# A change to a kernel

A Trainium2 kernel in raw Bass. Each change is traced through the code before it is run; then its result is given, and at the end why.

## The inputs

The reference program's inputs, by name, type and shape:

~~~text
x: float32 [12500, 128]
src: int32 [200000]
dst: int32 [200000]
edge_attr_64: float32 [200000, 64]
L0_gnn_W1: float32 [256, 128]
L0_gnn_b1: float32 [128]
L0_gnn_W2: float32 [128, 1]
L0_gnn_b2: float32 [1]
L0_gnn_Wl: float32 [128, 128]
L0_gnn_bl: float32 [128]
L1_gnn_W1: float32 [320, 128]
L1_gnn_b1: float32 [128]
L1_gnn_ln_g: float32 [128]
L1_gnn_ln_b: float32 [128]
L1_gnn_W2: float32 [128, 128]
L1_gnn_b2: float32 [128]
L1_gnn_gate_w: float32 [64, 1]
L1_gnn_gate_b: float32 [1]
L1_gnn_W_ih: float32 [384, 128]
L1_gnn_b_ih: float32 [384]
L1_gnn_W_hh: float32 [384, 128]
L1_gnn_b_hh: float32 [384]
~~~

## The kernel

This version passes the check below. Parts that the changes do not touch are left out, as marked.

~~~python
from contextlib import ExitStack, contextmanager
import concourse.bass as bass
from concourse import mybir
from concourse.alu_op_type import AluOpType as ALU
ACT = mybir.ActivationFunctionType
F32 = mybir.dt.float32
BF16 = mybir.dt.bfloat16
I32 = mybir.dt.int32
I16 = mybir.dt.int16
P = 128
N = 12500
E = 200000
D = 128
DE = 64
TILES = -(-N // P)
LASTROWS = N - (TILES - 1) * P
CHUNKS = -(-E // P)
BLOCKS = -(-(CHUNKS + TILES - 1) // P)
STEPS = BLOCKS * P
G = 8
R = 4
GROUPS = STEPS // G
BODIES = GROUPS // R
ROW = 2048
KEYROWS = ROW
EP = 125
EC = E // EP
# ... lines 28 to 33 stand in the diff
        ap, engines=(engine,), min_val=0, max_val=most,
        skip_runtime_bounds_check_because="the schedule bounds them")
    return values
# ... lines 37 to 39 left out
    def sem(name):
        held.append(nc.alloc_semaphore(name))
        return held[-1]
# ... lines 43 to 82 left out
    sb = lambda name, shape, dt: ctx.enter_context(nc.sbuf_tensor(name, shape, dt))
    sem = s.sem
# ... lines 85 to 96 left out
    w_in, zeroed, chain = sem("weights_in"), sem("w_zeroed"), sem("w_chain")
    turned, copied, folded, rows_done = sem("w_turned"), sem("w_copied"), sem("w_folded"), sem("rows_done")
# ... lines 99 to 193 left out
    plan, total, at = [], 2, 0
# ... lines 195 to 198 left out
        total, at = total + adds, left
    return plan
def sorted_at():
    _, before, adds, _, left = sort_plan()[-1]
# ... lines 203 to 209 left out
    turned = 0
    for n, (e, before, adds, at, left) in enumerate(sort_plan()):
# ... lines 212 to 244 left out
    turned = 0
    for e, before, adds, at, left in sort_plan():
# ... lines 247 to 258 left out
    turned = 0
    for e, before, adds, at, left in sort_plan():
# ... lines 261 to 267 left out
def prepare_stage(nc, s, ins):
    with ExitStack() as ctx:
        sb = lambda name, shape, dt: ctx.enter_context(nc.sbuf_tensor(name, shape, dt))
        sem = s.sem
# ... lines 272 to 274 left out
        dkey = sb("dkey", [P, EC], I32)
        dst_next = sb("dst_next", [P, EC], I32)
        padkey = sb("padkey", [P, P], I32)
# ... lines 278 to 282 left out
        turn = ctx.enter_context(nc.psum_tensor("turn", [P, 16, P], F32))
        xtp = ctx.enter_context(nc.psum_tensor("xtp", [P, 2, 4, P], F32))
        abp = ctx.enter_context(nc.psum_tensor("abp", [P, 2, 2, 2 * D], F32))
        load_weights, store_weights, turn_weights, fold_weights, clear_weights, beside = weights_work(
            nc, s, ins, ctx, turn)
        edges_in, w_in, x_pad = sem("edges_in"), sem("w_in"), sem("x_pad")
        x_in = [sem(f"x_in{i}") for i in range(4)]
        sort_dve, sort_turn, sort_evac = sem("sort_dve"), sem("sort_turn"), sem("sort_evac")
        dkey_made, keys_out = sem("dkey_made"), sem("keys_out")
# ... lines 292 to 295 left out
        NG = TILES // 2
# ... lines 297 to 299 left out
        with nc.Block() as block:
            @block.sync
            def _(sp):
# ... lines 303 to 324 left out
                load_weights(sp)
# ... lines 326 to 341 stand in the diff
                        load_x(i + 4)
# ... lines 343 to 353 left out
                sp.wait_ge(sort_dve, done)
# ... lines 355 to 361 stand in the diff
                nc.gpsimd.memset(xs[:, (NG - 1) % 4, 1, :], 0.0).then_inc(x_pad, 1)
# ... lines 363 to 438 left out
def regroup_stage(nc, s, ins):
    with ExitStack() as ctx:
        sb = lambda name, shape, dt: ctx.enter_context(nc.sbuf_tensor(name, shape, dt))
        sem = s.sem
# ... lines 443 to 445 left out
        edge, key, features = sb("edge_idx", [P, 1], I32), sb("edge_key_rows", [P, 1], I32), sb("ef_rows", [P, DE], F32)
        turn = ctx.enter_context(nc.psum_tensor("turn_again", [P, 16, P], F32))
# ... lines 448 to 451 left out
        order_out, edge_in, fetched, moved = sem("order_out"), sem("edge_in"), sem("fetched"), sem("moved")
# ... lines 453 to 457 left out
        with nc.Block() as block:
            @block.sync
            def _(sp):
                with sp.If(unsorted(sp, mybir.EngineType.SP)):
# ... lines 462 to 471 left out
                    with sp.Fori(0, CHUNKS - 1) as c:
# ... lines 473 to 476 left out
                        sp.dma_start(s.grouped_features[bass.ds(c * P, P), :], features[:, :]).then_inc(moved, 16)
                        sp.wait_ge(moved, c * 32 + 32)
# ... lines 479 to 485 stand in the diff
            def _(pool):
                with pool.If(unsorted(pool, mybir.EngineType.Pool)):
# ... lines 488 to 532 left out
def schedule_stage(nc, s):
    LAYERS = (0, 1)
    OFFSET = 2048
    with ExitStack() as ctx:
        def sb(name, shape, dt):
            return [ctx.enter_context(nc.sbuf_tensor(f"{name}_{l}", shape, dt)) for l in LAYERS]
        def sem(name):
            return [s.sem(f"{name}_{l}") for l in LAYERS]
        lastkey, ends_i = sb("lastkey", [P, BLOCKS], I32), sb("ends_i", [P, BLOCKS], I32)
        ends, ended = sb("ends", [P, BLOCKS], F32), sb("ended", [P, BLOCKS, TILES + 1], BF16)
        cnt, size, key, last_step, first_step, rank, offset = (
            sb(n, [TILES, w], F32) for n, w in (("cnt", 2), ("size", 1), ("key", 1), ("last_step", 1),
                                                ("first_step", 1), ("rank", 1), ("offset", 1)))
        offset_i, offset_parts = sb("offset_i", [TILES, 1], I32), sb("offset_parts", [TILES, 2], I32)
        key_sq, size_sq, size_row = (sb(n, [TILES, TILES], F32) for n in ("key_sq", "size_sq", "size_row"))
        before, smaller = sb("before", [TILES, TILES], F32), sb("smaller", [TILES, TILES], F32)
# ... lines 549 to 553 left out
        tile_i, order_i = sb("tile_i", [BLOCKS, P], I16), sb("order_i", [1, TILES], I16)
        columns = sb("columns_sb", [P, GROUPS, 2, G], I32)
# ... lines 556 to 561 stand in the diff
        place_in_bank, few_tiles = sb("place_in_bank_sb", [BLOCKS, 16, G], I16), sb("few_tiles_sb", [BLOCKS, 16, 3], I16)
# ... lines 563 to 567 left out
        few = [ctx.enter_context(nc.psum_tensor(f"few_{l}", [P, 512], F32)) for l in LAYERS]
# ... lines 569 to 572 left out
        chunk_turned = few[1][0:BLOCKS, 128:128 + P]
        tile_turned = [few[l][0:BLOCKS, 256:256 + P] for l in LAYERS]
        turned = ctx.enter_context(nc.psum_tensor("keys_turned", [P, 2, 4, P], F32))
# ... lines 576 to 578 left out
        chunk_made, rows_in, tiles_made, made, stored = (
            sem("chunk_made"), sem("rows_in"), sem("tiles_made"), sem("made"), sem("stored"))
        order_made = sem("order_made")
        setup, chunk_copied, chunk_up, edges_made = (
            s.sem("sched_setup"), s.sem("chunk_copied"), s.sem("chunk_up"), s.sem("edges_made"))
# ... lines 584 to 587 left out
        with nc.Block() as block:
            @block.sync
            def _(sp):
                for l, keys in enumerate((s.keys0, s.keys1)):
                    view = keys[0:STEPS, :].rearrange("(p j) e -> p j e", j=BLOCKS)[:, :, P - 1:P]
                    with nc.allow_non_contiguous_dma(reason="one key of each chunk"):
                        sp.dma_start(lastkey[l][:, :].rearrange("p (j a) -> p j a", a=1), view).then_inc(last_in[l], 16)
# ... lines 595 to 600 stand in the diff
                    sp.wait_ge(tiles_made[l], 1)
                    sp.dma_start(s.tile_of[l].rearrange("a (b p) -> (a b) p", p=P), tile_i[l][:, :]).then_inc(stored[l], 16)
# ... lines 603 to 608 left out
                for l in LAYERS:
                    sp.wait_ge(made[l], 1 + len(widths))
                    sp.dma_start(s.columns[l][:, :, :, :], columns[l][:, :, :, :]).then_inc(stored[l], 16)
                    sp.wait_ge(rows_made[l], 2)
# ... lines 613 to 619 stand in the diff
                    pool.wait_ge(chunk_made[l], 1)
                    for b in range(BLOCKS):
# ... lines 622 to 672 left out
            def _(dve):
# ... lines 674 to 750 left out
                for l in LAYERS:
# ... lines 752 to 779 left out
                    dve.tensor_scalar(few_tiles[l][:, :, 2:3], most[l][:, :, :], -1.0, float(TILES + 1),
                                      ALU.mult, ALU.add).then_inc(sides[l], 1)
                for l in LAYERS:
# ... lines 783 to 790 stand in the diff
                        dve.tensor_copy(stepkey[l][:, b * P:e * P],
                                        turned[:, n % 2].rearrange("p k e -> p (k e)")[:, 0:(e - b) * P]
# ... lines 793 to 817 left out
PAIRS = TILES // 2
START0, START1 = 19, 18
# ... lines 820 to 826 stand in the diff
            steps(o * R + q, q, o, most=most)
            nodes(o * R + q, q, o)
    body(0)
    with engine.Fori(1, 4) as o:
        for q in range(R):
            steps(o * R + q, q, o, early=True)
    for o in range(4, THREE // R + 2):
        body(o)
    with engine.Fori(THREE // R + 2, TWO // R) as o:
# ... lines 836 to 843 stand in the diff
def most_tiles(g, most):
    if isinstance(g, int):
        return 0 if g < THREE else 3 if g < TWO else 2
    return most
def pair_at(start, q, o, phase):
# ... lines 849 to 853 left out
# ... lines 854 to 859 stand in the diff
    return not isinstance(g, int) or g >= n
def layer0_stage(nc, s, ins):
    W = D + 1
    LAST = START0 + 4 * (PAIRS - 1) + 15
    with ExitStack() as ctx:
        sb = lambda name, shape, dt: ctx.enter_context(nc.sbuf_tensor(name, shape, dt))
        ps = lambda name, shape, dt: ctx.enter_context(nc.psum_tensor(name, shape, dt))
        sem = s.sem
# ... lines 868 to 879 left out
# ... lines 880 to 885 stand in the diff
        slot = [(k // 3, (k % 3) * W) for k in range(G)]
        w_in, zeroed, steps_in = sem("w2_in"), sem("zeroed"), sem("steps_in")
# ... lines 888 to 890 left out
        hotT_made, pre_made, pre_used, dotted = sem("hotT_made"), sem("pre_made"), sem("pre_used"), sem("dotted")
        sig_made, mask_made, hotw_made = sem("sig_made"), sem("mask_made"), sem("hotw_made")
        scattered, added = sem("scattered_up"), sem("added")
        issue, act_go, sp_go, dve_go = sem("issue"), sem("act_go"), sem("sp_go"), sem("dve_go")
        tile_order = sb("order_row", [1, TILES], I16)
        step_rows = sb("step_rows0", [2, STEPS], I16)
# ... lines 897 to 901 left out
        sums, half, den, has_edges, ka, kx = (
            sb(n, [P, 2, 1], F32) for n in ("sums", "half", "den", "has_edges", "ka", "kx"))
# ... lines 904 to 923 left out
        with nc.Block() as block:
            @block.sync
            def _(sp):
# ... lines 927 to 930 left out
                def load_spread(g, q):
                    row = s.place_rows[0].rearrange("s e -> (s e)").rearrange("(a n) -> a n", a=1)
                    sp.dma_start(spread[q][:, :], row[:, bass.ds(g * (G * P), G * P)].to_broadcast([P, G * P])
                                 ).then_inc(spread_in[q], 16)
# ... lines 935 to 960 left out
                with nc.allow_non_contiguous_dma(reason="a row for every partition"):
                    sp.dma_start(w2[:, :], ins["L0_gnn_W2"].rearrange("d a -> a d").to_broadcast([P, D])
                                 ).then_inc(w_in, 16)
                    sp.dma_start(b2[:, :], ins["L0_gnn_b2"].rearrange("(a d) -> a d", a=1).to_broadcast([P, 1])
                                 ).then_inc(w_in, 16)
                sp.dma_start(wl[:, :], ins["L0_gnn_Wl"]).then_inc(w_in, 16)
# ... lines 967 to 972 stand in the diff
                    sp.wait_ge(hotT_made, (o - 1) * R + q + 1)
                    sp.sem_inc(sp_go, 1)
                    load_spread(g, q)
                    sp.wait_ge(hotw_made, (o - 1) * (2 * R) + 2 * q + 2)
                    sp.sem_inc(sp_go, 1)
# ... lines 978 to 983 stand in the diff
# ... lines 984 to 1004 left out
                    if i is not None:
# ... lines 1006 to 1012 stand in the diff
# ... lines 1013 to 1036 left out
            def _(pe):
# ... lines 1038 to 1040 left out
                def steps(g, q, o, early=False, most=0):
                    if has(g, 0):
                        par = q % 2
                        tiles = load_values(nc, mybir.EngineType.PE, tile_of[0:1, bass.ds(g * G, G)], TILES - 1)
                    folds = most_tiles(g - 1, most) if has(g, 1) else 0
# ... lines 1046 to 1051 stand in the diff
                                pe.wait_ge(pre_used, g * 2 + half - 1)
                            for k in range(4 * half, 4 * half + 4):
# ... lines 1054 to 1059 stand in the diff
                        for k in range(G):
                            if k % 4 == 0:
                                pe.wait_ge(hotw_made, g * 2 + k // 4 - 1)
                            there = out[:, v % 2, 0:W] if k == 0 else out[:, v % 2, bass.ds(places[k], W)]
                            last = nc.tensor.matmul(there, hotw[v % 2][:, k, :], bx[v][:, k, D:D + W],
                                                    start=(k == 0), stop=(k == G - 1))
                        last.then_inc(scattered, 3)
                    elif has(g, 1):
                        v = (q - 1) % R
                        for k in range(G):
                            bank, at = slot[k]
                            if k % 4 == 0:
                                pe.wait_ge(hotw_made, g * 2 + k // 4 - 1)
                            if used(g, 2) and at == 0:
                                pe.wait_ge(added, (g - 2) * G + min(k + 3, G))
                            last = nc.tensor.matmul(out[:, bank, at:at + W], hotw[v % 2][:, k, :],
                                                    bx[v][:, k, D:D + W], start=True, stop=True)
                            if k in (2, 5, 7):
                                last.then_inc(scattered, 1)
# ... lines 1079 to 1111 left out
            def _(act):
# ... lines 1113 to 1115 left out
                def steps(g, q, o, early=False, most=0):
                    par, other = q % 2, 1 - q % 2
                    if has(g, 0):
                        act.wait_ge(spread_in[q], o * 16 + 16)
                        if used(g, 1):
                            act.wait_ge(hotT_made, g)
                        act.sem_inc(act_go, 1)
                        nc.scalar.activation(off[:, :], spread[q][:, :], ACT.Square,
                                             bias=s.minus_part[:, 0:1]).then_inc(off_made, 1)
                        act.wait_ge(off_made, g + 1)
                        if used(g, 2):
                            act.wait_ge(pre_made, g * 2 - 2)
# ... lines 1128 to 1133 stand in the diff
                            act.wait_ge(mask_made, g - 2)
                        act.sem_inc(act_go, 1)
                        nc.scalar.activation(sig[:, other, :], logit[:, other, :], ACT.Sigmoid,
                                             bias=b2[:, 0:1]).then_inc(sig_made, 1)
                        act.wait_ge(sig_made, g)
                        if used(g, 3):
                            act.wait_ge(hotw_made, g * 2 - 4)
# ... lines 1141 to 1146 stand in the diff
                        tiles = tile_pair(mybir.EngineType.Activation, i)
# ... lines 1148 to 1333 left out
def layer1_stage(nc, s, ins, result):
    W = D + 1
    LAST = START1 + 4 * (PAIRS - 1) + 17
    with ExitStack() as ctx:
# ... lines 1338 to 1354 stand in the diff
        sq = sb("sq", [P, 4, D], BF16)
        off, off_made = sb("off1", [P, G * P], F32), sem("off1_made")
        ss, lnv, rstd = (sb(n, [P, 2, G], F32) for n in ("ss", "lnv", "rstd1"))
# ... lines 1358 to 1364 stand in the diff
        cols_in = [sem(f"cols1_in{q}") for q in range(R)]
# ... lines 1366 to 1372 stand in the diff
        scaled, z_made = sem("z_scaled"), sem("z_made")
        scattered, added = sem("scattered1_up"), sem("added1")
        fixed = out[:, 2:3, 0:3 * D].rearrange("p a d -> p (a d)")
        fixed_made = sem("fixed1_made")
        issue, act_go, sp_go, dve_go = sem("issue1"), sem("act_go1"), sem("sp_go1"), sem("dve_go1")
# ... lines 1378 to 1383 left out
        sums, aggT, xT = ([sb(f"{n}{t}", [P, P], F32) for t in range(2)] for n in ("sums", "aggT", "xT"))
# ... lines 1385 to 1393 left out
        sums_made, T_made, T_evac, gru_made, gru_read = (
            sem("sums_made"), sem("T_made"), sem("T_evac"), sem("gru_made"), sem("gru_read"))
        gates_up, new_made, t1_made, t2_made, wx_made = (
            sem("gates_up"), sem("new_made"), sem("t1_made"), sem("t2_made"), sem("wx_made"))
# ... lines 1398 to 1403 stand in the diff
            r = i * 2 + t
            return load_values(nc, engine, tile_order[0:1, bass.ds(r, 1)], TILES - 2)[0]
        def tile_at(start, q, o, phase):
            for t in range(2):
                i = pair_at(start, q, o, phase + 2 * t)
                if i is not None:
                    return i, t
            return None, 0
        with nc.Block() as block:
            @block.sync
            def _(sp):
# ... lines 1415 to 1418 left out
                def load_spread(g, q):
                    row = s.place_rows[1].rearrange("s e -> (s e)").rearrange("(a n) -> a n", a=1)
                    sp.dma_start(spread[q % 2][:, :], row[:, bass.ds(g * (G * P), G * P)].to_broadcast([P, G * P])
                                 ).then_inc(spread_in[q % 2], 16)
                for q in range(R):
# ... lines 1424 to 1429 stand in the diff
                for q in range(2):
                    load_spread(q, q)
                row = lambda name, n: ins[name].rearrange("(a d) -> a d", a=1).to_broadcast([P, n])
                sp.dma_start(ln_g[:, :], row("L1_gnn_ln_g", D)).then_inc(w_in, 16)
# ... lines 1434 to 1453 stand in the diff
                    i, t = tile_at(START1, q, o, 2)
# ... lines 1455 to 1469 left out
                    if i is not None:
# ... lines 1471 to 1473 left out
                        for t in range(2):
                            if isinstance(tiles[t], int):
                                sp.dma_start(result[(TILES - 1) * P:N, :],
# ... lines 1477 to 1494 stand in the diff
                        sp.wait_ge(hotw_made, (o - 1) * (2 * R) + 2 * q + 2)
                        sp.sem_inc(sp_go, 1)
# ... lines 1497 to 1508 stand in the diff
                pool.wait_ge(zeroed, 1)
# ... lines 1510 to 1522 left out
                with pool.Fori(1, BODIES) as o:
                    for q in range(R):
                        pool.wait_ge(cols_in[q], o * 16 + 16)
                        pool.wait_ge(pre_used, (o - 1) * (3 * R) + 3 * q + 3)
                        pool.sem_inc(issue, 1)
# ... lines 1528 to 1535 stand in the diff
                def turn_sums(q, o):
# ... lines 1537 to 1569 stand in the diff
                    folds = most_tiles(g - 3, most) if has(g, 3) else 0
# ... lines 1571 to 1612 left out
# ... lines 1613 to 1627 stand in the diff
                        act.sem_inc(act_go, 1)
# ... lines 1629 to 1642 left out
                    if i is not None and not early:
                        act.wait_ge(T_made, i * 2 + t + 1)
# ... lines 1645 to 1651 stand in the diff
                                act.wait_ge(ss_made, g * 2 - 2 + half)
                            act.sem_inc(act_go, 1)
# ... lines 1654 to 1667 left out
                def nodes(g, q, o):
# ... lines 1669 to 1695 left out
                    if i is not None:
# ... lines 1697 to 1704 left out
                        act.sem_inc(act_go, 1)
                        nc.scalar.activation(g_rstd[:, :], g_lnv[:, :], ACT.Exp, scale=-0.5).then_inc(g_rstd_made, 1)
# ... lines 1707 to 1718 stand in the diff
                dve.wait_ge(zeroed, R + 3)
# ... lines 1720 to 1861 left out
def program(nc, ins, out):
    with ExitStack() as ctx:
        s = Shared()
        sb = lambda name, shape, dt: ctx.enter_context(nc.sbuf_tensor(name, shape, dt))
        sem = lambda name: ctx.enter_context(nc.semaphore(name))
        s.lane, s.minus_part, s.one = sb("lane", [P, P], F32), sb("minus_part", [P, 1], F32), sb("one", [P, 1], F32)
        s.ident_b, s.ident_f = sb("ident_b", [P, P], BF16), sb("ident_f", [P, P], F32)
        s.ones_f = sb("ones_f", [1, P], F32)
        s.tile_of = [nc.dram_tensor(f"tile_of{l}", (1, STEPS), I16).ap() for l in range(2)]
        s.place_in_bank = [nc.dram_tensor(f"place_in_bank{l}", (1, STEPS), I16).ap() for l in range(2)]
# ... lines 1872 to 1877 stand in the diff
        s.keys0 = nc.dram_tensor("keys0", (KEYROWS, P), I32).ap()
        s.keys1 = nc.dram_tensor("keys1", (STEPS, P), I32).ap()
        s.falls, s.unsorted = sb("falls", [P, 1], F32), sb("unsorted", [1, 1], I32)
        s.edge_key = nc.dram_tensor("edge_key", (E, 1), I32).ap()
        s.order = nc.dram_tensor("order", (KEYROWS * P, 1), I32).ap()
        s.grouped_features = nc.dram_tensor("grouped_features", (E, DE), F32).ap()
# ... lines 1884 to 1888 left out
        s.w1cd, s.w1e = sb("w1cd", [P, 2 * D], F32), sb("w1e", [DE, D], F32)
# ... lines 1890 to 1906 left out
        with ExitStack() as late:
            s.acc = late.enter_context(nc.sbuf_tensor("acc", [P, TILES + 2, D + 1], F32))
# ... lines 1909 to 1927 left out
~~~

## The check

Each version is built for the chip and then run in the instruction-level simulator with its race detector on. The run must end, and the outputs must be finite and agree with the reference within bounds. A version can fail by a data race, a semaphore race, a deadlock, NaN or inf, wrong values, a read of memory that it has not written, or a refusal by the build. The simulator fills memory that was never written with NaN and refuses most reads of bytes that still belong to an earlier tile.

## Change 1, to the kernel above

~~~diff
--- before.py
+++ after.py
@@ -28,6 +28,12 @@
 BASE = 1 << 28
 LOW = (1 << 14) - 1
 PAD = BASE | (LOW << 14)
+TURNED = 1280
+EF_GROUPS = -(-E // TURNED)
+EF_COLUMNS = (EF_GROUPS - 1) * TURNED + TURNED
+LAST_CHUNK = EF_COLUMNS // P - 1
+EF_REST = E - (EF_GROUPS - 1) * TURNED
+assert EF_REST % 5 == 0 and EF_REST <= TURNED // 2 and (CHUNKS - 1 + G) * P <= EF_COLUMNS
 assert N <= LOW and EP * EC == E and BODIES * R * G == STEPS and E % P == 64
 def load_values(nc, engine, ap, most):
     _, values = nc.values_load_multi_w_load_instructions(
@@ -326,16 +332,8 @@
                 sp.dma_start(s.bx[0:N, D:2 * D], ins["x"][:, :]).then_inc(x_copied, 16)
                 sp.wait_ge(dkey_made, 2)
                 flat = s.keys1.rearrange("r e -> (r e)")
-                whole = (E // P) * P
-                cut = whole - (EP - 1) * EC
-                sp.dma_start(flat[0:(EP - 1) * EC].rearrange("(p c) -> p c", c=EC),
-                             dkey[0:EP - 1, :]).then_inc(keys_out, 16)
-                sp.dma_start(flat[(EP - 1) * EC:whole].rearrange("(a c) -> a c", a=1),
-                             dkey[EP - 1:EP, 0:cut]).then_inc(keys_out, 16)
-                sp.dma_start(flat[whole:whole + 64].rearrange("(a c) -> a c", a=1),
-                             padkey[0:1, 0:64]).then_inc(keys_out, 16)
-                sp.dma_start(flat[whole + 64:whole + P].rearrange("(a c) -> a c", a=1),
-                             dkey[EP - 1:EP, cut:EC]).then_inc(keys_out, 16)
+                sp.dma_start(flat[0:E].rearrange("(p c) -> p c", c=EC), dkey[0:EP, :]).then_inc(keys_out, 16)
+                sp.dma_start(flat[E:E + 64].rearrange("(a c) -> a c", a=1), padkey[0:1, 0:64]).then_inc(keys_out, 16)
                 sp.dma_start(s.keys1[CHUNKS:STEPS, :], padkey[0:STEPS - CHUNKS, :]).then_inc(keys_out, 16)
                 for i in range(NG):
                     if i + 4 < NG:
@@ -355,7 +353,7 @@
                 sp.dma_start(s.keys0.rearrange("(p c) e -> p (c e)", p=P),
                              keys[left].bitcast(I32)[:, :]).then_inc(keys_out, 16)
                 sp.wait_ge(x_copied, 16)
-                sp.wait_ge(keys_out, 16 * 6)
+                sp.wait_ge(keys_out, 16 * 4)
             @block.gpsimd
             def _(pool):
                 pool.wait_ge(xT_made, NG - 4)
@@ -479,7 +477,7 @@
                         sp.sem_inc(go_sp, 1)
                     sp.dma_start(edge[:, :], s.order[E - P:E, :]).then_inc(edge_in, 16)
                     sp.wait_ge(fetched, CHUNKS * 32)
-                    sp.dma_start(flat[CHUNKS * P - 64:CHUNKS * P, :], key[64:P, :]).then_inc(moved, 16)
+                    sp.dma_start(flat[E - 64:E, :], key[64:P, :]).then_inc(moved, 16)
                     sp.dma_start(s.grouped_features[E - P:E, :], features[:, :]).then_inc(moved, 16)
                     sp.wait_ge(moved, CHUNKS * 32)
             @block.gpsimd
@@ -556,6 +554,9 @@
         one = lambda name, shape, dt: ctx.enter_context(nc.sbuf_tensor(name, shape, dt))
         side_rows = one("side_rows", [P, BLOCKS, P], I32)
         edge_i, chunk_x = one("edge_i", [BLOCKS, P], I16), one("chunk_x", [P, BLOCKS], F32)
+        chunk_row, in_last = one("chunk_row", [BLOCKS, 16, G], F32), one("in_last", [BLOCKS, 16, G], F32)
+        lasts, start = one("lasts", [BLOCKS, 16, 1], F32), one("start", [BLOCKS, 16, 1], F32)
+        pieces, parts_made = one("pieces_sb", [BLOCKS, 16, 3], I16), s.sem("parts_made")
         tile_x, ne, eq = sb("tile_x", [P, BLOCKS], F32), sb("ne", [BLOCKS, 16, G], F32), sb("eq", [BLOCKS, 16, G], F32)
         by_group, rank_in, mid, mids = (sb(n, [BLOCKS, 16, G], F32) for n in ("by_group", "rank_in", "mid", "mids"))
         second, most = sb("second", [BLOCKS, 16, 1], F32), sb("most", [BLOCKS, 16, 1], F32)
@@ -595,6 +596,9 @@
                 for l in LAYERS:
                     sp.wait_ge(order_made[l], 1)
                     sp.dma_start(s.tile_order[l][:, :], order_i[l][:, :]).then_inc(stored[l], 16)
+                sp.wait_ge(parts_made, 6)
+                sp.dma_start(s.pieces.rearrange("a (b n) -> (a b) n", b=BLOCKS),
+                             pieces.rearrange("b g k -> b (g k)")).then_inc(stored[1], 16)
                 sp.wait_ge(edges_made, 1)
                 sp.dma_start(s.edge_of.rearrange("a (b p) -> (a b) p", p=P), edge_i[:, :]).then_inc(stored[1], 16)
                 for l in LAYERS:
@@ -613,7 +617,7 @@
                     sp.dma_start(s.place_rows[l].rearrange("(b p) e -> p b e", p=P),
                                  place_rows[l][:, :, :]).then_inc(stored[l], 16)
                 for l in LAYERS:
-                    sp.wait_ge(stored[l], 16 * (6 + l))
+                    sp.wait_ge(stored[l], 16 * (6 + 2 * l))
             @block.gpsimd
             def _(pool):
                 for l, keys in enumerate((s.keys0, s.keys1)):
@@ -783,8 +787,22 @@
                     dve.wait_ge(counted_up[l], 1)
                     if l == 0:
                         dve.wait_ge(chunk_up, 1)
-                        dve.tensor_scalar(edge_i[:, :], chunk_turned, 2.0, float((E - P) // 64),
-                                          ALU.mult, ALU.min).then_inc(edges_made, 1)
+                        dve.tensor_scalar(edge_i[:, :], chunk_turned, float(LAST_CHUNK), None,
+                                          ALU.min).then_inc(edges_made, 1)
+                        dve.tensor_copy(chunk_row[:, :, :],
+                                        chunk_turned.rearrange("b (g k) -> b g k", k=G)).then_inc(parts_made, 1)
+                        dve.tensor_tensor(in_last[:, :, :], ne[1][:, :, :], mid[1][:, :, :], ALU.add).then_inc(parts_made, 1)
+                        dve.wait_ge(parts_made, 2)
+                        dve.reduce_sum(lasts[:, :, :], in_last[:, :, :], axis=mybir.AxisListType.X).then_inc(parts_made, 1)
+                        dve.tensor_scalar(pieces[:, :, 0:1], chunk_row[:, :, 0:1], float(CHUNKS - 1), None, ALU.min)
+                        dve.wait_ge(parts_made, 3)
+                        dve.scalar_tensor_tensor(start[:, :, :], lasts[:, :, :], -1.0, chunk_row[:, :, G - 1:G],
+                                                 ALU.mult, ALU.add).then_inc(parts_made, 1)
+                        dve.tensor_scalar(pieces[:, :, 2:3], lasts[:, :, :], -1.0, float(G),
+                                          ALU.mult, ALU.add).then_inc(parts_made, 1)
+                        dve.wait_ge(parts_made, 4)
+                        dve.tensor_scalar(pieces[:, :, 1:2], start[:, :, :], 1.0, float(CHUNKS - 1),
+                                          ALU.add, ALU.min).then_inc(parts_made, 1)
                     for n, (b, e) in enumerate(quads):
                         n += l * len(quads)
                         dve.wait_ge(turned_up, n + 1)
@@ -820,7 +838,7 @@
 FILL = 9
 THREE, TWO = 40, 76
 assert THREE % R == 0 and THREE * G > 3 * TILES and TWO % R == 0 and TWO * G > 6 * (TILES - 1)
-assert TILES % 2 == 0
+assert TILES % 2 == 0 and THREE + 4 + EF_GROUPS + 4 <= GROUPS and 2 * R + THREE + 4 + EF_GROUPS >= GROUPS
 def loop_slots(engine, steps, nodes, last):
     def body(o, most=0):
         for q in range(R):
@@ -836,8 +854,10 @@
         body(o, 3)
     for o in range(TWO // R, TWO // R + 2):
         body(o)
-    with engine.Fori(TWO // R + 2, BODIES) as o:
+    with engine.Fori(TWO // R + 2, BODIES - 2) as o:
         body(o, 2)
+    for o in range(BODIES - 2, BODIES):
+        body(o)
     for g in range(GROUPS, last + 1):
         steps(g, g % R, g // R)
         nodes(g, g % R, g // R)
@@ -854,6 +874,11 @@
     return i
 def later(i, n):
     return not isinstance(i, int) or i >= n
+def ef_group(g, back, most):
+    i = g - (THREE + 4) - back
+    if isinstance(g, int):
+        return i if 0 <= i < EF_GROUPS else None
+    return i if most else None
 def has(g, back):
     return not isinstance(g, int) or 0 <= g - back < GROUPS
 def used(g, n):
@@ -880,6 +905,11 @@
         tiny = sb("tiny", [P, 1], F32)
         pre = ps("pre", [P, G, D], F32)
         out = ps("scattered", [P, 3, 512], F32)
+        ef = [sb(f"turn{q}", [P, 5, 2, DE], F32) for q in range(R)]
+        efT = [sb(f"turned{i}", [P, TURNED // 2], F32) for i in range(2)]
+        ef_in = [sem(f"turn_in{q}") for q in range(R)]
+        ef_turned, ef_evac, ef_out = sem("turned"), sem("turned_copied"), sem("turned_out")
+        ef_ps = out[:, 2, :]
         fixed = ps("fixed", [P, 2, D], F32)
         lane, weight = fixed[:, 0, :], fixed[:, 1, :]
         fixed_made = sem("fixed_made")
@@ -967,6 +997,27 @@
                 sp.dma_start(bias[:, :, :].rearrange("p a d -> p (a d)"),
                              s.plain_rows[:, 0:2 * D].to_broadcast([P, 2 * D])).then_inc(w_in, 16)
                 sp.wait_ge(steps_in, 64)
+                def load_features(g, q, most, features):
+                    i = ef_group(g, 0, most)
+                    if i is None:
+                        return
+                    if not isinstance(i, int) or i >= R:
+                        sp.wait_ge(ef_turned, i * 2 - 6)
+                        sp.sem_inc(sp_go, 1)
+                    if isinstance(i, int) and i == EF_GROUPS - 1:
+                        sp.dma_start(ef[q][0:EF_REST // 5, :, 0, :],
+                                     features[E - EF_REST:E, :].rearrange("(p j) f -> p j f", j=5)).then_inc(ef_in[q], 16)
+                    else:
+                        sp.dma_start(ef[q][:, :, :, :], features[bass.ds(i * TURNED, TURNED), :].rearrange(
+                            "(a p j) f -> p j a f", a=2, j=5)).then_inc(ef_in[q], 16)
+                def store_features(g, q, most):
+                    i = ef_group(g, 4, most)
+                    if i is not None:
+                        sp.wait_ge(ef_evac, i * 2 + 2)
+                        sp.sem_inc(sp_go, 1)
+                        for half in range(2):
+                            sp.dma_start(s.efT[:, bass.ds(i * TURNED + half * (TURNED // 2), TURNED // 2)],
+                                         efT[q % 2][half * DE:half * DE + DE, :]).then_inc(ef_out, 16)
                 def steps(g, q, o, early=False, most=0):
                     if not has(g, 0) or not used(g, R):
                         return
@@ -978,6 +1029,12 @@
                     sp.wait_ge(rows_in[q], o * (16 * G))
                     sp.sem_inc(sp_go, 1)
                     load_cols(g, q)
+                def run(features):
+                    def steps_features(g, q, o, early=False, most=0):
+                        steps(g, q, o, early, most)
+                        load_features(g, q, most, features)
+                        store_features(g, q, most)
+                    loop_slots(sp, steps_features, nodes, LAST)
                 def nodes(g, q, o):
                     i = pair_at(START0, q, o, 2)
                     if i is not None:
@@ -1006,7 +1063,12 @@
                         sp.wait_ge(c_made, i + 1)
                         sp.sem_inc(sp_go, 1)
                         store_tiles(i, s.c, c, c_out)
-                loop_slots(sp, steps, nodes, LAST)
+                regrouped = load_values(nc, mybir.EngineType.SP, s.unsorted[0:1, 0:1], 1)[0]
+                with sp.If(regrouped):
+                    run(s.grouped_features)
+                with sp.Else():
+                    run(ins["edge_attr_64"])
+                sp.wait_ge(ef_out, 32 * EF_GROUPS)
                 sp.wait_ge(x1_out, 32 * PAIRS)
                 sp.wait_ge(c_out, 32 * PAIRS)
                 sp.wait_ge(x1T_out, 32 * PAIRS)
@@ -1046,6 +1108,11 @@
                     if folds:
                         places = load_values(nc, mybir.EngineType.PE, in_bank[0:1, bass.ds((g - 1) * G, G)], 2 * W)
                     if has(g, 0):
+                        i = ef_group(g, 3, most)
+                        if i is not None:
+                            pe.wait_ge(ef_evac, i * 2 + 1)
+                            nc.tensor.transpose(ef_ps[:, 0:P], ef[(q - 3) % R][:, 4, :, :].rearrange("p a f -> p (a f)"),
+                                                s.ident_f[:, :]).then_inc(ef_turned, 1)
                         pe.wait_ge(hotT_made, g + 1)
                         for half in range(2):
                             if used(g, 1):
@@ -1054,6 +1121,18 @@
                                 last = nc.tensor.matmul(pre[:, k, :], hotT[par][:, k * P:(k + 1) * P],
                                                         s.near[:, bass.ds(tiles[k], 1), :], start=True, stop=True)
                             last.then_inc(pre_made, 1)
+                        i = ef_group(g, 2, most)
+                        if i is not None:
+                            pe.wait_ge(ef_in[(q - 2) % R], (o - (11 if q >= 2 else 12)) * 16 + 16)
+                            if not isinstance(i, int) or i >= 1:
+                                pe.wait_ge(ef_evac, i * 2)
+                            else:
+                                pe.wait_ge(added, THREE * G)
+                            for j in range(4):
+                                last = nc.tensor.transpose(ef_ps[:, j * P:j * P + P],
+                                                           ef[(q - 2) % R][:, j, :, :].rearrange("p a f -> p (a f)"),
+                                                           s.ident_f[:, :])
+                            last.then_inc(ef_turned, 1)
                     if folds:
                         v = (q - 1) % R
                         pe.wait_ge(added, max(g - 2, THREE) * G if isinstance(g, int) else g * G - 2 * G)
@@ -1128,6 +1207,12 @@
                         act.sem_inc(act_go, 1)
                         nc.scalar.activation(hotT[par][:, :], off[:, :], ACT.Relu, bias=s.one[:, 0:1],
                                              scale=-1.0).then_inc(hotT_made, 1)
+                        i = ef_group(g, 3, most)
+                        if i is not None:
+                            act.wait_ge(ef_turned, i * 2 + 2)
+                            act.sem_inc(act_go, 1)
+                            nc.scalar.copy(efT[other].rearrange("f (p j) -> f j p", j=5)[:, 4:5, :],
+                                           ef_ps[:, 0:P].rearrange("f (j p) -> f j p", j=1)).then_inc(ef_evac, 1)
                     if has(g, 1):
                         act.wait_ge(dotted, g)
                         if used(g, 3):
@@ -1141,6 +1226,14 @@
                         act.sem_inc(act_go, 1)
                         nc.scalar.activation(mask[:, other, :], sig[:, other, :], ACT.Identity,
                                              bias=tiny[:, 0:1]).then_inc(mask_made, 1)
+                        i = ef_group(g, 2, most)
+                        if i is not None:
+                            act.wait_ge(ef_turned, i * 2 + 1)
+                            if not isinstance(i, int) or i >= 2:
+                                act.wait_ge(ef_out, i * 32 - 32)
+                            act.sem_inc(act_go, 1)
+                            nc.scalar.copy(efT[par].rearrange("f (p j) -> f j p", j=5)[:, 0:4, :],
+                                           ef_ps.rearrange("f (j p) -> f j p", j=4)).then_inc(ef_evac, 1)
                 def nodes(g, q, o):
                     i = pair_at(START0, q, o, 1)
                     if i is not None:
@@ -1338,17 +1431,16 @@
         sb = lambda name, shape, dt: ctx.enter_context(nc.sbuf_tensor(name, shape, dt))
         ps = lambda name, shape, dt: ctx.enter_context(nc.psum_tensor(name, shape, dt))
         sem = s.sem
-        step_rows = sb("step_rows1", [3, STEPS], I16)
+        step_rows, pieces = sb("step_rows1", [3, STEPS], I16), sb("pieces1", [1, 3 * GROUPS], I16)
         tile_of, edge_of, in_bank = step_rows[0:1, :], step_rows[1:2, :], step_rows[2:3, :]
         few_tiles = sb("few_tiles1", [1, 3 * GROUPS], I16)
         tile_order = sb("order_row1", [1, TILES], I16)
         cols = [sb(f"cols1_{q}", [P, 2, G], I32) for q in range(R)]
         spread = [sb(f"spread1_{q}", [P, G * P], BF16) for q in range(2)]
         crows = [sb(f"crows{q}", [P, G, W], F32) for q in range(R)]
-        ef = [sb(f"ef{q}", [P, G, DE], F32) for q in range(R)]
+        efT = [sb(f"efT1_{q}", [DE, (2 * G - 1) * P], F32) for q in range(2)]
         hotT = [sb(f"hotT1_{i}", [P, G * P], F32) for i in range(2)]
-        efT = [sb(f"efT{i}", [P, G // 2, P], F32) for i in range(2)]
-        w1e2 = sb("w1e2", [P, 2, W], F32)
+        w1e = sb("w1e_gate", [DE, W], F32)
         hotw = [sb(f"hotw1_{i}", [P, G, P], F32) for i in range(2)]
         h = [sb(f"h1_{i}", [P, G, W], F32) for i in range(2)]
         z = [sb(f"z{i}", [P, G, W], F32) for i in range(2)]
@@ -1358,7 +1450,7 @@
         eg, eg1, gate = (sb(n, [P, 2, G], F32) for n in ("eg", "eg1", "gate"))
         ln_g, neg_b, gb, eps = (
             sb(n, [P, w], F32) for n, w in (("ln_g", D), ("neg_b", D), ("neg_gate_b", 1), ("eps1", 1)))
-        efT_ps = ps("efT_ps", [P, G // 2, P], F32)
+        sums_ps = ps("sums_ps", [P, 512], F32)
         pre = ps("pre1", [P, 3, 512], F32)
         out = ps("scattered1", [P, 3, 512], F32)
         w_in, zeroed, steps_in, negated = sem("w1_in"), sem("zeroed1"), sem("steps1_in"), sem("negated")
@@ -1366,7 +1458,7 @@
         spread_in = [sem(f"spread1_in{q}") for q in range(2)]
         rows_in = [sem(f"c_in{q}") for q in range(R)]
         ef_in = [sem(f"ef_in{q}") for q in range(R)]
-        hotT_made, ef_turned, efT_made = sem("hotT1_made"), sem("ef_turned"), sem("efT_made")
+        hotT_made = sem("hotT1_made")
         pre_made, pre_used, gate_read = sem("pre1_made"), sem("pre1_used"), sem("gate_read")
         ss_made, ln_made, rstd_made = sem("ss_made"), sem("ln_made"), sem("rstd1_made")
         eg1_made, gates_made, hotw_made = sem("eg1_made"), sem("gates_made"), sem("hotw1_made")
@@ -1398,6 +1490,7 @@
         kept_made, y_made, stats_up, var_up, g_ln_made, g_rstd_made, o_made = (
             sem("kept_made"), sem("gy_made"), sem("g_stats"), sem("g_var"), sem("g_ln_made"), sem("g_rstd_made"),
             sem("o_made"))
+        ef_before = TWO // R * (16 * G - 32)
         def one_tile(engine, i, t):
             if isinstance(i, int) and i == PAIRS - 1 and t == 1:
                 return TILES - 1
@@ -1424,6 +1517,7 @@
                     load_cols(q, q)
                 sp.dma_start(tile_of, s.tile_of[1][:, :]).then_inc(steps_in, 16)
                 sp.dma_start(edge_of, s.edge_of[:, :]).then_inc(steps_in, 16)
+                sp.dma_start(pieces[:, :], s.pieces[:, :]).then_inc(steps_in, 16)
                 sp.dma_start(tile_order[:, :], s.tile_order[1][:, :]).then_inc(steps_in, 16)
                 sp.dma_start(in_bank, s.place_in_bank[1][:, :]).then_inc(steps_in, 16)
                 sp.dma_start(few_tiles[:, :], s.few_tiles[1][:, :]).then_inc(steps_in, 16)
@@ -1434,20 +1528,28 @@
                 sp.dma_start(neg_b[:, :], row("L1_gnn_ln_b", D)).then_inc(w_in, 16)
                 sp.dma_start(gb[:, :], row("L1_gnn_gate_b", 1)).then_inc(w_in, 16)
                 sp.wait_ge(zeroed, 1)
-                for half in range(2):
-                    there = slice(half * DE, (half + 1) * DE)
-                    sp.dma_start(w1e2[there, half, 0:D], s.w1e[:, :]).then_inc(w_in, 16)
-                    sp.dma_start(w1e2[there, half, D:W], ins["L1_gnn_gate_w"]).then_inc(w_in, 16)
+                sp.dma_start(w1e[:, 0:D], s.w1e[:, :]).then_inc(w_in, 16)
+                sp.dma_start(w1e[:, D:W], ins["L1_gnn_gate_w"]).then_inc(w_in, 16)
                 sp.dma_start(wfold[:, :], s.wfold[:, :]).then_inc(w_in, 16)
                 sp.dma_start(whh[:, :], s.whh[:, :]).then_inc(w_in, 16)
                 sp.dma_start(bias[:, :], s.row_parts[:, 4 * D:8 * D]).then_inc(w_in, 16)
                 sp.dma_start(fold_row[:, :], s.plain_rows[:, 2 * D:6 * D].to_broadcast([P, 4 * D])).then_inc(w_in, 16)
-                sp.wait_ge(steps_in, 80)
-                def load_features(g, q, features):
-                    edges = load_values(nc, mybir.EngineType.SP, edge_of[0:1, bass.ds(g * G, G)], (E - P) // 64)
+                sp.wait_ge(steps_in, 96)
+                def load_features(g, q):
+                    steps_at = load_values(nc, mybir.EngineType.SP, edge_of[0:1, bass.ds(g * G, G)], LAST_CHUNK)
                     for k in range(G):
-                        sp.dma_start(ef[q][:, k, :],
-                                     features[bass.ds(edges[k] * 64, P), :]).then_inc(ef_in[q], 16)
+                        sp.dma_start(efT[q % 2][:, k * P:k * P + P],
+                                     s.efT[:, bass.ds(steps_at[k] * P, P)]).then_inc(ef_in[q], 16)
+                def load_first_piece(g, q):
+                    at = load_values(nc, mybir.EngineType.SP, pieces[0:1, bass.ds(g * 3, 1)], CHUNKS - 1)[0]
+                    sp.dma_start(efT[q % 2][:, 0:G * P], s.efT[:, bass.ds(at * P, G * P)]).then_inc(ef_in[q], 16)
+                def load_last_piece(g, q, o):
+                    sp.wait_ge(ef_in[q], o * 32 + ef_before + 16)
+                    sp.sem_inc(sp_go, 1)
+                    at = load_values(nc, mybir.EngineType.SP, pieces[0:1, bass.ds(g * 3 + 1, 1)], CHUNKS - 1)[0]
+                    there = load_values(nc, mybir.EngineType.SP, pieces[0:1, bass.ds(g * 3 + 2, 1)], G)[0]
+                    sp.dma_start(efT[q % 2][:, bass.ds(there * P, (G - 1) * P)],
+                                 s.efT[:, bass.ds(at * P, (G - 1) * P)]).then_inc(ef_in[q], 16)
                 def rows_at(table, tile):
                     return table[tile * P:tile * P + P, :] if isinstance(tile, int) else table[bass.ds(tile * P, P), :]
                 def nodes(g, q, o):
@@ -1477,18 +1579,15 @@
                                              o_rows[0:LASTROWS, t, :]).then_inc(o_out, 16)
                             else:
                                 sp.dma_start(rows_at(result, tiles[t]), o_rows[:, t, :]).then_inc(o_out, 16)
-                def load_all(features):
-                    for q in range(R):
-                        load_features(q, q, features)
-                    for q in range(2, R):
-                        sp.wait_ge(hotT_made, q - 1)
-                        load_spread(q, q)
-                    def steps(g, q, o, early=False, most=0):
-                        if not has(g, 0) or not used(g, R):
-                            return
-                        sp.wait_ge(ef_turned, (o - 1) * R + q + 1)
-                        sp.sem_inc(sp_go, 1)
-                        load_features(g, q, features)
+                for q in range(2):
+                    load_features(q, q)
+                for q in range(2, R):
+                    sp.wait_ge(hotT_made, q - 1)
+                    load_spread(q, q)
+                def steps(g, q, o, early=False, most=0):
+                    if has(g, 1) and (g > TWO if isinstance(g, int) else most == 2):
+                        load_last_piece(g - 1, (q - 1) % R, o - 1 if q == 0 else o)
+                    if has(g, 0) and used(g, R):
                         sp.wait_ge(hotT_made, (o - 1) * R + q + 3)
                         sp.sem_inc(sp_go, 1)
                         load_spread(g, q)
@@ -1497,12 +1596,14 @@
                         sp.wait_ge(rows_in[q], o * (16 * G))
                         sp.sem_inc(sp_go, 1)
                         load_cols(g, q)
-                    loop_slots(sp, steps, nodes, LAST)
-                regrouped = load_values(nc, mybir.EngineType.SP, s.unsorted[0:1, 0:1], 1)[0]
-                with sp.If(regrouped):
-                    load_all(s.grouped_features)
-                with sp.Else():
-                    load_all(ins["edge_attr_64"])
+                    if has(g, 0) and used(g, 2):
+                        sp.wait_ge(pre_made, (o - 1) * (3 * R) + 3 * q + 9)
+                        sp.sem_inc(sp_go, 1)
+                        if most_tiles(g, most) == 2:
+                            load_first_piece(g, q)
+                        else:
+                            load_features(g, q)
+                loop_slots(sp, steps, nodes, LAST)
                 sp.wait_ge(o_out, 32 * PAIRS)
             @block.gpsimd
             def _(pool):
@@ -1528,8 +1629,8 @@
                         gather(q)
             @block.tensor
             def _(pe):
-                pe.wait_ge(steps_in, 80)
-                pe.wait_ge(w_in, 16 * 11)
+                pe.wait_ge(steps_in, 96)
+                pe.wait_ge(w_in, 16 * 9)
                 pe.wait_ge(zeroed, R + 3)
                 pe.wait_ge(added, 1)
                 pe.wait_ge(ones_made, 1)
@@ -1537,33 +1638,24 @@
                     i, t = tile_at(START1, q, o, 2)
                     if i is not None:
                         pe.wait_ge(sums_made, i * 2 + t + 1)
-                        pe.wait_ge(efT_made, min(o * R + q + 1, GROUPS) if isinstance(o, int) else o * R + q + 1)
-                        nc.tensor.transpose(efT_ps[:, 0, :], sums[t][:, :], s.ident_f[:, :]).then_inc(T_made, 1)
+                        nc.tensor.transpose(sums_ps[:, 0:P], sums[t][:, :], s.ident_f[:, :]).then_inc(T_made, 1)
                 def steps(g, q, o, early=False, most=0):
-                    if has(g, 0):
-                        pe.wait_ge(ef_in[q], o * (16 * G) + 16 * G)
-                        if used(g, 1):
-                            pe.wait_ge(efT_made, g)
-                        i, t = tile_at(START1, (q - 1) % R, o - (1 if q == 0 else 0), 2)
-                        if i is not None and not early:
-                            pe.wait_ge(T_evac, i * 2 + t + 1)
-                        for k in range(G // 2):
-                            last = nc.tensor.transpose(efT_ps[:, k, :],
-                                                       ef[q][:, 2 * k:2 * k + 2, :].rearrange("p a d -> p (a d)"),
-                                                       s.ident_f[:, :])
-                        last.then_inc(ef_turned, 1)
                     if has(g, 1):
                         par = (q - 1) % 2
                         tiles = load_values(nc, mybir.EngineType.PE, tile_of[0:1, bass.ds((g - 1) * G, G)], TILES - 1)
-                        pe.wait_ge(efT_made, g)
+                        p1, o1 = (q - 1) % R, o - 1 if q == 0 else o
+                        if most_tiles(g - 1, most) == 2:
+                            pe.wait_ge(ef_in[p1], o1 * 32 + ef_before + 32)
+                        else:
+                            pe.wait_ge(ef_in[p1], o1 * (16 * G) + 16 * G)
                         pe.wait_ge(hotT_made, g)
                         for b, (first, end) in enumerate(thirds):
                             if used(g, 2):
                                 pe.wait_ge(pre_used, g * 3 + b - 5)
                             for k in range(first, end):
                                 at = slot[k][1]
-                                nc.tensor.matmul(pre[:, b, at:at + W], efT[par][:, k // 2, :],
-                                                 w1e2[:, k % 2, :], start=True, stop=False)
+                                nc.tensor.matmul(pre[:, b, at:at + W], efT[p1 % 2][:, k * P:k * P + P],
+                                                 w1e[:, :], start=True, stop=False)
                                 last = nc.tensor.matmul(pre[:, b, at:at + D], hotT[par][:, k * P:(k + 1) * P],
                                                         s.near[:, bass.ds(tiles[k], 1), :], start=False, stop=True)
                             last.then_inc(pre_made, 1)
@@ -1613,15 +1705,10 @@
             def _(act):
                 act.preload_act_table_set("natural_log_exp_and_others")
                 act.wait_ge(negated, 2)
-                act.wait_ge(steps_in, 80)
+                act.wait_ge(steps_in, 96)
                 def steps(g, q, o, early=False, most=0):
                     par, other = q % 2, 1 - q % 2
                     if has(g, 0):
-                        act.wait_ge(ef_turned, g + 1)
-                        if used(g, 2):
-                            act.wait_ge(pre_used, g * 3 - 3)
-                        act.sem_inc(act_go, 1)
-                        nc.scalar.copy(efT[par][:, :, :], efT_ps[:, :, :]).then_inc(efT_made, 1)
                         act.wait_ge(spread_in[q % 2], o * (16 * R // 2) + 16 * (q // 2) + 16)
                         if used(g, 1):
                             act.wait_ge(hotT_made, g)
@@ -1645,7 +1732,7 @@
                         if later(i, 1):
                             act.wait_ge(gru_made, i * 2 + t - 1)
                         act.sem_inc(act_go, 1)
-                        nc.scalar.copy(aggT[t][:, :], efT_ps[:, 0, :]).then_inc(T_evac, 1)
+                        nc.scalar.copy(aggT[t][:, :], sums_ps[:, 0:P]).then_inc(T_evac, 1)
                     if has(g, 1):
                         for half in range(2):
                             if used(g, 2) or half:
@@ -1707,12 +1794,12 @@
                 loop_slots(act, steps, nodes, LAST)
             @block.vector
             def _(dve):
-                dve.memset(w1e2[:, :, :], 0.0).then_inc(zeroed, 1)
+                dve.memset(w1e[:, :], 0.0).then_inc(zeroed, 1)
                 dve.memset(eps[:, :], 1e-5)
                 dve.memset(ones[:, :], 1.0).then_inc(ones_made, 1)
                 dve.memset(acc[:, :, 0:W], 0.0).then_inc(added, 1)
-                dve.wait_ge(w_in, 16 * 11)
-                dve.wait_ge(steps_in, 80)
+                dve.wait_ge(w_in, 16 * 9)
+                dve.wait_ge(steps_in, 96)
                 dve.tensor_scalar(neg_b[:, :], neg_b[:, :], -1.0, None, ALU.mult).then_inc(negated, 1)
                 dve.tensor_scalar(gb[:, :], gb[:, :], -1.0, None, ALU.mult).then_inc(negated, 1)
                 dve.wait_ge(negated, 2)
@@ -1872,6 +1959,8 @@
         s.few_tiles = [nc.dram_tensor(f"few_tiles_row{l}", (1, 3 * GROUPS), I16).ap() for l in range(2)]
         s.tile_order = [nc.dram_tensor(f"tile_order{l}", (1, TILES), I16).ap() for l in range(2)]
         s.edge_of = nc.dram_tensor("edge_of", (1, STEPS), I16).ap()
+        s.pieces = nc.dram_tensor("pieces_row", (1, 3 * GROUPS), I16).ap()
+        s.efT = nc.dram_tensor("features_turned", (DE, EF_COLUMNS), F32).ap()
         s.columns = [nc.dram_tensor(f"columns{l}", (P, GROUPS, 2, G), I32).ap() for l in range(2)]
         s.place_rows = [nc.dram_tensor(f"place_rows{l}", (STEPS, P), BF16).ap() for l in range(2)]
         s.const_i, s.const_f = sem("const_i"), sem("const_f")
~~~

### Trace

1. Hunks in order.
   - Constants: TILES=98, CHUNKS=1563, BLOCKS=13, STEPS=1664, GROUPS=208, BODIES=52, EF_GROUPS=157, EF_COLUMNS=200960, LAST_CHUNK=1569, EF_REST=320.
   - Prepare: `keys1` is stored in three DMAs, with the pad moved behind the last 64 edges, and `keys_out` goes 6 to 4. Regroup: the tail lands at `E - 64:E`.
   - Schedule: `pieces`, `parts_made`, `edge_i` in chunks, `stored` 16*(6+2l).
   - `loop_slots`: the last two bodies are unrolled. `ef_group` is new.
   - Layer 0: `ef`, `efT`, `ef_in`, `ef_turned`, `ef_evac`, `ef_out`, with `out` bank 2 as `ef_ps`. SP runs under If/Else.
   - Layer 1: features come from `s.efT` into two buffers. `w1e`, `sums_ps`, w_in 9 and steps_in 96 replace older forms, and the feature transposes with their waits are removed.
   - Program: DRAM `pieces_row` and `features_turned`.

2. Constants. 200000-156*1280=320, a multiple of 5 and below 640. (1562+8)*128=200960 meets the bound exactly. 40+4+157+4=205≤208, and 8+44+157=209≥208. The asserts hold.

3. Keys. `flat[0:E]` takes 125 rows of 1600, `flat[E:E+64]` takes the pad, and row 1563 begins at 200064. Every byte has one writer. Three DMAs plus `keys0` make 4*16. Waits in lines 343 to 353 are not printed.

4. Schedule. The order is copy (1), in_last (2), lasts (3), start (4), pieces column 2 (5), column 1 (6). The waits at 2, 3 and 4 precede their readers. Column 0 has no increment but precedes others on the strict FIFO Vector queue before SP waits for 6. Layer 1 stores gain exactly one, so 8*16 fits. The definitions of `ne` and `mid` are unseen.

5. Do the pieces stay in bounds? The first reads chunks up to 1562+7=1569. The last reads seven chunks from at most 1562 into column `there`≤8, ending at 15 chunks, the width of `efT1`. All eight used columns get first-piece data. Bounds hold.

6. Layer 0 loop. Group i loads at g=44+i, transposes at 46+i and 47+i, and stores at 48+i. The first Fori with `most=3` starts at g=48, where the store has i=0. The later Fori ends at g=199, i=155. Group 156 loads at 200 and stores at 204, both unrolled. Every i from 0 to 156 is served.

7. Is the `ef_in` count right? For i=0, g=46, q=2, o=11, giving 16. For i=2, g=48, q=0, o=12, giving 16. For i=4, g=50, q=2, o=12, giving 32. Slot `(q - 2) % R` equals i%4. Reloading waits `ef_turned, i * 2 - 6`, which covers group i-4 completely.

8. Bank 2 of `out`. Slots 6 and 7 use it only for groups below THREE. PE at i=0 waits `added, THREE * G`=320, and later folds use `v % 2`, banks 0 and 1. Four transposes are evacuated at 2i+1, the fifth waits for that, and the next group waits 2i+2. PE and ACT do not meet there.

9. Layout. Input row a*640+5p+j becomes `ef[p,j,a,:]`. The transpose has rows a*64+f, and ACT writes column 5p+j. The store puts it in column a*640+5p+j. The last group fills 64 partitions, while the rest holds group 152's finite data. Its stored columns reach 200960, so `features_turned` is entirely written.

10. Can ACT's wait on `ef_out` be met by other increments? Both halves of every store do `.then_inc(ef_out, 16)` on one semaphore. ACT copies group i into `efT[par]` after `act.wait_ge(ef_out, i * 32 - 32)`. The intended meaning is that stores 0 to i-2 are complete.

    Take i=2, g=48. ACT first does the `has(g, 0)` copy of group 1 and raises `ef_evac` to 4. Only afterwards, behind `dotted` and the sigmoid work, does it wait for `ef_out`≥32, meant for store 0.

    SP issues store 0 at g=48. Store 1, at g=49, waits `ef_evac, i * 2 + 2`=4, already raised by that earlier ACT copy.

11. Is there another SP wait between stores 0 and 1 that holds store 1 back? At g=49 the printed waits are `hotT_made` 46, `hotw_made` 92, `rows_in[1]`, and `load_features` i=5 with `ef_turned`≥4. All are produced before, or independently of, ACT's wait. None reads `ef_out`. Nothing printed in `store_features` waits for store 0 to complete.

    Two stores, four DMAs, can therefore be in flight on `ef_out` while ACT waits for 32. The Trainium skill's DMA page says completion is not FIFO per issuing engine, and that two in-flight DMAs sharing a semaphore can satisfy a wait meant for the earlier one. Store 1's engine increments can fill the count while store 0 still reads `efT[0]`, which ACT then overwrites. For a middle trip, i=100 waits 3168 and store 99 is already permitted. At i=156 the wait is 4960, with the same shape. The loads avoid this with one semaphore per slot; this store does not.

12. Deadlock. ACT step g+1 needs `ef_turned` from PE transposes issued before PE's scatter in that same step. PE's next wait, 2i+1, is reached by ACT without needing a later PE step. No cycle shows.

13. Layer 1 counts. `ef_before`=19*(128-32)=1824. At g=76, o=19: 608+1824=2432=19*128, then +16 and +32. Group 207's last piece is issued at step 208. First-piece loading waits `pre_made` 3(g-1), so group g-2 has released the buffer. The last piece waits for the first, so overlapping writes are ordered.

14. Weights. `w_in` loses two DMAs, 11 to 9; `steps_in` gains one, 80 to 96. `w1e` rows 0 to 63 are all written. K=64 matches both operands.

15. `sums_ps` lost the PE waits on `efT_made` and on `T_evac`. Turn n+1 shows only `sums_made`. Whether a GRU wait holds it behind ACT's copy stands in lines left out, so this remains unproved either way.

16. SBUF growth in layer 0 is 4*2560+2*2560=15360 bytes per partition. The full sum cannot be formed.

17. Weighing. The data layout, counts and bounds agree. The printed fault is `ef_out`: a wait for an older store while a newer one on the same semaphore is allowed, first at i=2. It is met in layer 0, before the less certain `sums_ps` question. The forecast is a semaphore race. The reservation is that the store spacing may let the older DMA finish, or the detector may accept one queue's order.

Verdict before the run: it fails with a semaphore race (chance of passing: 42 in 100).

### Result

The version failed with a semaphore race.

~~~text
SemaphoreRace: Activation (I-19563) waits for semaphore $109 turned_out >= 32, which can be met by SP (I-8517) (incremented it to 16), SP (I-8522) (incremented it to 32) and also by SP (I-8603) (incremented it to 48), SP (I-8608) (incremented it to 64): on hardware the wait may pass after either.
~~~

## Trying a fix

Steps 10 and 11 found this. Activation's wait for `turned_out` >= 32 is the wait at i=2, meant for store 0 (SP I-8517, I-8522). Store 1 (I-8603, I-8608, to 48 and 64) may already count. Each `efT` buffer needs its own semaphore.

~~~diff
--- before.py
+++ after.py
@@ -909,5 +909,6 @@
         efT = [sb(f"turned{i}", [P, TURNED // 2], F32) for i in range(2)]
         ef_in = [sem(f"turn_in{q}") for q in range(R)]
-        ef_turned, ef_evac, ef_out = sem("turned"), sem("turned_copied"), sem("turned_out")
+        ef_turned, ef_evac = sem("turned"), sem("turned_copied")
+        ef_out = [sem(f"turned_out{i}") for i in range(2)]
         ef_ps = out[:, 2, :]
         fixed = ps("fixed", [P, 2, D], F32)
@@ -1018,5 +1019,5 @@
                         for half in range(2):
                             sp.dma_start(s.efT[:, bass.ds(i * TURNED + half * (TURNED // 2), TURNED // 2)],
-                                         efT[q % 2][half * DE:half * DE + DE, :]).then_inc(ef_out, 16)
+                                         efT[q % 2][half * DE:half * DE + DE, :]).then_inc(ef_out[q % 2], 16)
                 def steps(g, q, o, early=False, most=0):
                     if not has(g, 0) or not used(g, R):
@@ -1069,5 +1070,6 @@
                 with sp.Else():
                     run(ins["edge_attr_64"])
-                sp.wait_ge(ef_out, 32 * EF_GROUPS)
+                for n in range(2):
+                    sp.wait_ge(ef_out[n], 32 * ((EF_GROUPS + 1 - n) // 2))
                 sp.wait_ge(x1_out, 32 * PAIRS)
                 sp.wait_ge(c_out, 32 * PAIRS)
@@ -1231,5 +1233,5 @@
                             act.wait_ge(ef_turned, i * 2 + 1)
                             if not isinstance(i, int) or i >= 2:
-                                act.wait_ge(ef_out, i * 32 - 32)
+                                act.wait_ge(ef_out[par], i * 16 - 16 * par)
                             act.sem_inc(act_go, 1)
                             nc.scalar.copy(efT[par].rearrange("f (p j) -> f j p", j=5)[:, 0:4, :],
~~~

Group i and store i-2 share a parity, and i * 16 - 16 * par is 32 for i=2 and 3, then 64. Store i follows `ef_evac`, which follows ACT's wait, so its increments are ordered after that wait. The final counts are 32*79 and 32*78. One more semaphore is taken. The main risk is a fault in layer 1 that the first one hid, such as `sums_ps` without its old waits. Chance of passing: 74 in 100.

The patched version passed the check.

The pass confirms the repair for the checker; the patched version was not run on a chip. It cures the fault: a store's increments on its buffer's semaphore are ordered after the wait for the store before it there. Two stores may still overlap; the price is one more semaphore. "Each `efT` buffer needs its own semaphore" is too strong: an SP wait for the older store before the next one would also do. The check reports no other fault in the patched version.

## Why change 1 failed

The rule is in the message and in the Trainium skill's DMA page: DMAs finish independently, so a count reached while two are in flight on one semaphore does not say which has landed. Where the increments are DMAs', one that a wait does not count is safe only when ordered after the wait, or after the increments counted. On a chip ACT could overwrite `efT[0]` while store 0 still reads it; harm is possible, not run. Nothing protected these lines before the change, which brings them in.

The trace in hindsight. The forecast of the trace was right. Steps 10 and 11 decided it. The recounts hold: 46 and 92 at g=49, 3168 for i=100, 4960 for i=156.

Step 15 left open the lost PE waits around `sums_ps`. The patched version keeps those lines, so the check accepts them; the chip is not thereby settled. Steps 3, 4 and 15 touched left-out lines and said so. The closing reservation, that spacing or queue order might spare it, is answered by the message for the checker.

To carry over. When a change adds DMA stores from alternating buffers, check whether the next buffer's store may be issued before the wait for the older one has passed and before the older one's increments have arrived; if so, and both increment one semaphore, that wait does not prove the older store is done.
